# A change to a kernel

A Trainium2 kernel in raw Bass. Each change is traced through the code before it is run; then its result is given, and at the end why.

## The inputs

From the reference program:

~~~python
kernel_name = 'mk_vit_tower_d1_tok_img256_r4_719273'
~~~

The reference program's inputs, by name, type and shape:

~~~text
x: float32 [64, 1, 84, 84]
L0_tok_W: float32 [7, 64]
L0_tok_b: float32 [64]
L0_attn_Q: float32 [8, 32, 64]
L0_attn_K: float32 [8, 32, 64]
L0_attn_VO: float32 [8, 64, 64]
L0_ffn_gamma: float32 [64]
L0_ffn_beta: float32 [64]
L0_ffn_Wr: float32 [64, 8]
L0_ffn_br: float32 [8]
L0_ffn_W1: float32 [8, 64, 128]
L0_ffn_b1: float32 [8, 128]
L0_ffn_W2: float32 [8, 128, 64]
L0_ffn_b2: float32 [8, 64]
~~~

## The kernel

This version passes the check below. Parts that the changes do not touch are left out, as marked.

~~~python
import concourse.bass as bass
from concourse import mybir
from contextlib import ExitStack
F32 = mybir.dt.float32
F32R = mybir.dt.float32r
BF16 = mybir.dt.bfloat16
ALU = mybir.AluOpType
ACT = mybir.ActivationFunctionType
AX = mybir.AxisListType
IMGS, PX, T, D = 64, 84, 64, 64
GRID = 8
HEADS, R = 8, 32
EXPERTS, HID = 8, 128
HALVES, PAIRS = 2, 16
NPAIR = HALVES * PAIRS
GP = 4
GCOL = GP * 2 * T
NG = NPAIR // GP
TOK = IMGS * T
MAPS = 7
FROWS = 64
QCOL = 512
NQ = TOK // (2 * QCOL)
EPS = 1e-5
BIG = -3.0e38
MAGIC = 0x5F3759DF
I32 = mybir.dt.int32
BUSY = (3, 10, 9, 9)
X_BANKS = (0, 1, 2, 3, 5, 6, 7, 5)
def vit_block(nc, x, tok_w, tok_b, wq, wk, wvo, gamma, beta, wr, br, w1, b1, w2, b2,
              ops_c, square_c, pick_c, out):
    ctx = ExitStack()
    with ctx:
        def sb(name, shape, dt=F32):
            return ctx.enter_context(nc.sbuf_tensor(name, shape, dt))
        def sem(name):
            return ctx.enter_context(nc.semaphore(name))
# ... lines 38 to 70 left out
        xT = sb("xT", [128, TOK], F32R)
        xfT = sb("xfT", [128, TOK], F32R)
        mean = sb("mean", [128, 8 * NQ])
        var = sb("var", [128, 8 * NQ])
# ... lines 75 to 90 left out
        rs = sb("rs", [128, 2, HEADS])
        oT = sb("oT", [128, NPAIR * T])
        w1_s = sb("w1_s", [128, EXPERTS * HID])
        w1a = sb("w1a", [128, EXPERTS * HID], F32R)
        w1b = sb("w1b", [128, EXPERTS * HID], F32R)
        b1_s = sb("b1_s", [HID, EXPERTS])
        b1f = sb("b1f", [HID, EXPERTS])
        w2_s = sb("w2_s", [HID, EXPERTS, D])
        b2_s = sb("b2_s", [24, D])
        b2r = sb("b2r", [24, D])
        b2p = sb("b2p", [24, 3, D], BF16)
        wr_s = sb("wr_s", [128, EXPERTS])
        wrab = sb("wrab", [128, 2 * EXPERTS], F32R)
        br_s = sb("br_s", [128, EXPERTS])
        brf = sb("brf", [128, EXPERTS])
        lg = sb("lg", [128, 16, EXPERTS])
        lg2 = sb("lg2", [128, 16, EXPERTS])
        oh1 = sb("oh1", [128, 16, EXPERTS])
        oh2 = sb("oh2", [128, 16, EXPERTS])
        ca = sb("ca", [128, 16, EXPERTS])
        top1 = sb("top1", [128, 16])
        top2 = sb("top2", [128, 16])
        at = sb("at", [128, 16])
        lead = sb("lead", [128, 2, 16])
        g1 = sb("g1", [128, 16])
        g2 = sb("g2", [128, 16])
        gp = sb("gp", [128, 16, 3, EXPERTS], BF16)
        gT = sb("gT", [24, TOK], BF16)
        gTs = sb("gTs", [24, 2 * QCOL], BF16)
        banks = ctx.enter_context(nc.psum_tensor("banks", [128, 8, 512], F32))
        ps = [banks[:, b, :] for b in range(8)]
        VPB, TB, OB, SIDE = ps[4], ps[5], ps[6], ps[7]
        YB = ps[6]
        ld_x = [sem(f"ld_x{c}") for c in range(4)]
        ld_row, ld_con, ld_tok, ld_att, ld_ffn, ld_ffp = (sem(n) for n in ("ld_row", "ld_con", "ld_tok", "ld_att", "ld_ffn", "ld_ffp"))
        busy_sb = sem("busy_sb")
        zeroed, consts, wtok_sb, wprep, bias_mm, bias_sb = (sem(n) for n in ("zeroed", "consts", "wtok_sb", "wprep", "bias_mm", "bias_sb"))
        t0_mm, t0_act, t0_dve, t1_mm, t1_act, t1_dve = (sem(n) for n in ("t0_mm", "t0_act", "t0_dve", "t1_mm", "t1_act", "t1_dve"))
        ft_mm, ft_sb, mean_mm, h_mm, h_sb = (sem(n) for n in ("ft_mm", "ft_sb", "mean_mm", "h_mm", "h_sb"))
        qk_mm, qk_half, qk_sb = sem("qk_mm"), sem("qk_half"), sem("qk_sb")
        dve_step = sem("dve_step")
        centred, squared, normed, part1, part2 = (sem(n) for n in ("centred", "squared", "normed", "part1", "part2"))
        xt_mm, xt_act, xt_dve = sem("xt_mm"), sem("xt_act"), sem("xt_dve")
        x_mm, x_sb, prep_mm, prep_sb = sem("x_mm"), sem("x_sb"), sem("prep_mm"), sem("prep_sb")
        s_mm, mx_done, s_sub, e_done, sm_done, r_done, p_norm = (sem(n) for n in (
            "s_mm", "mx_done", "s_sub", "e_done", "sm_done", "r_done", "p_norm"))
        t_mm, t_sb, v_mm, v_sb, o_mm, o_sb = (sem(n) for n in ("t_mm", "t_sb", "v_mm", "v_sb", "o_mm", "o_sb"))
        side_mm, side_free = sem("side_mm"), sem("side_free")
        join_mm, join_sb, mean_sb, lg_sb, pool_step = (sem(n) for n in ("join_mm", "join_sb", "mean_sb", "lg_sb", "pool_step"))
        rstd_sb, gates_mm, gates_sb = sem("rstd_sb"), sem("gates_mm"), sem("gates_sb")
        lead_v, lead_t, gate_sp = sem("lead_v"), sem("lead_t"), sem("gate_sp")
        gts_sb, u_mm, g_mm, hid_sb, hw_sb, y_mm, y_sb, yt_mm, h_out, stored = (sem(n) for n in (
            "gts_sb", "u_mm", "g_mm", "hid_sb", "hw_sb", "y_mm", "y_sb", "yt_mm", "h_out", "stored"))
        block = ctx.enter_context(nc.Block())
        def halfs(t, f):
            return t[:, 2 * f:2 * f + 2].rearrange("p k a j e -> p (k a j) e")
        def centre(engine, f):
            c = slice(16 * f, 16 * f + 16)
            return engine.tensor_tensor(halfs(xc, f), halfs(h, f), mean[:, c].unsqueeze(2).to_broadcast([128, 16, D]), ALU.subtract)
        def apply(engine, f):
            c = slice(16 * f, 16 * f + 16)
            return engine.tensor_tensor(halfs(sq, f), halfs(xc, f), rstd[:, c].unsqueeze(2).to_broadcast([128, 16, D]), ALU.mult)
        def second_part(engine, f):
            c = slice(16 * f, 16 * f + 16)
            return engine.tensor_tensor(x12[:, c, 1, :], halfs(sq, f), x12[:, c, 0, :], ALU.subtract)
        def gates(engine, link, f):
            up = lambda ap: ap.unsqueeze(2).to_broadcast([128, 16, EXPERTS])
            engine.wait_ge(lead_t, f + 1)
            engine.tensor_scalar(g1[:, :], lead[:, 1, :], 0.5, 0.5, ALU.mult, ALU.add)
            link(engine.tensor_scalar(g2[:, :], lead[:, 1, :], -0.5, 0.5, ALU.mult, ALU.add))
            engine.tensor_tensor(oh1[:, :, :], oh1[:, :, :], up(g1[:, :]), ALU.mult)
            link(engine.tensor_tensor(oh2[:, :, :], oh2[:, :, :], up(g2[:, :]), ALU.mult))
            link(engine.tensor_tensor(oh1[:, :, :], oh1[:, :, :], oh2[:, :, :], ALU.add))
        def gate_parts(engine, link):
            link(engine.tensor_copy(gp[:, :, 0, :], oh1[:, :, :]))
            link(engine.tensor_tensor(oh2[:, :, :], oh1[:, :, :], gp[:, :, 0, :], ALU.subtract))
            link(engine.tensor_copy(gp[:, :, 1, :], oh2[:, :, :]))
            engine.tensor_tensor(gp[:, :, 2, :], oh2[:, :, :], gp[:, :, 1, :], ALU.subtract).then_inc(gate_sp, 1)
        def attention(slot, side):
            with slot.engine.Fori(0, NG // 4) as i:
                for q in range(2):
                    for p in range(GP):
                        slot(i * 2 + q, q, p, i * (2 * GP) + (q * GP + p), 2)
            for g in range(NG // 2, NG):
                for p in range(GP):
                    slot(g, g % 2, p, g * GP + p, min(2, NG - 1 - g))
                    side(0, (g - NG // 2) * GP + p)
        def feed_forward(step, side, before_loop=lambda: None):
            for k in range(NQ // 2):
                step(k, lambda n: side(1, 8 * k + n))
            before_loop()
            with step.engine.Fori(NQ // 2, NQ) as k:
                step(k, lambda n: None)
        def on(engine):
            def mark(f):
                f.engine = engine
                return f
            return mark
# ... lines 189 to 206 left out
        def _(pool):
# ... lines 208 to 222 left out
            steps = [0]
            def link(ins):
                steps[0] += 1
                ins.then_inc(pool_step, 1)
                pool.wait_ge(pool_step, steps[0])
            pool.wait_ge(ld_ffn, 16 * 4)
            pool.tensor_copy(pick[:, :, :], pick_f[:, :, :]).then_inc(wprep, 1)
            pool.wait_ge(ld_ffp, 16 * 11)
            link(pool.tensor_copy(b2p[:, 0, :], b2_s[:, :]))
            link(pool.tensor_tensor(b2r[:, :], b2_s[:, :], b2p[:, 0, :], ALU.subtract))
            link(pool.tensor_copy(b2p[:, 1, :], b2r[:, :]))
            pool.tensor_tensor(b2p[:, 2, :], b2r[:, :], b2p[:, 1, :], ALU.subtract).then_inc(wprep, 1)
            pool.wait_ge(mean_sb, 1)
            pool.wait_ge(h_sb, 2)
            centre(pool, 1).then_inc(centred, 1)
            def norm(n, b):
                pool.wait_ge(r_done, n + 1)
                pool.tensor_tensor(
                    pn[:, b, :].rearrange("p (q o u) -> p o q u", o=2, u=T),
                    ex[:, b, :].rearrange("p (o q u) -> p o q u", o=2, u=T),
                    rs[:, b, :].rearrange("p (o q) -> p o q", o=2).unsqueeze(3).to_broadcast([128, 2, 4, T]),
                    ALU.mult).then_inc(p_norm, 1)
            norm(0, 0)
            @on(pool)
            def slot(g, gb, p, n, left):
                if p < GP - 1 or left >= 1:
                    norm(n + 1, (p + 1) % 2)
# ... lines 250 to 259 left out
        def _(act):
# ... lines 261 to 267 left out
            for c in (1, 3):
                act.wait_ge(t0_mm, c + 1)
                act.activation(t0[:, 4 * c:4 * c + 4, :].rearrange("p m w -> p (m w)"), ps[c][:, 0:4 * PX], ACT.Copy).then_inc(t0_act, 1)
            for c in (1, 3):
                act.wait_ge(t1_mm, c + 1)
                act.activation(t1[:, :, 4 * c:4 * c + 4, :].rearrange("w r m i -> w m r i"),
                               ps[4 + c][0:PX, :].rearrange("w (m r i) -> w m r i", m=4, i=GRID), ACT.Copy).then_inc(t1_act, 1)
            def residual(f):
                for a in range(2):
                    act.wait_ge(h_mm, 2 * f + a + 1)
                    if f == 0:
                        act.wait_ge(centred, a + 1)
                    act.activation(h[:, 2 * f:2 * f + 2, a, :, :], ps[2 + 2 * f + a][:, :].rearrange("p (q j e) -> p q j e", q=2, e=D),
                                   ACT.Copy).then_inc(h_sb, 1)
            def squares(f, count):
                act.wait_ge(centred, count)
                act.activation(halfs(sq, f), halfs(xc, f), ACT.Square).then_inc(squared, 1)
            def first_part(f, count):
                act.wait_ge(normed, count)
                act.activation(x12[:, 16 * f:16 * f + 16, 0, :].bitcast(F32R), halfs(sq, f), ACT.Copy).then_inc(part1, 1)
            def xt_out(c):
                act.wait_ge(xt_mm, c + 1)
                f, q, a = c // 4, (c // 2) % 2, c % 2
                act.activation(
                    xT[:, :].rearrange("p (f m a j i) -> p f a j m i", f=2, m=PAIRS, a=2, i=GRID)[:, f, a, 4 * q:4 * q + 4],
                    ps[X_BANKS[c]][:, :].rearrange("p (j m i) -> p j m i", j=4, i=GRID), ACT.Copy).then_inc(xt_act, 1)
            squares(0, 2)
            residual(1)
            residual(0)
            act.wait_ge(qk_mm, 1)
            act.activation(qk1[:, :], ps[6][:, :], ACT.Copy, scale=1.0 / 8.0).then_inc(qk_half, 1)
            squares(1, 3)
            first_part(0, 1)
            xt_out(1)
            xt_out(3)
            def x_twice(g, gb):
                act.wait_ge(x_mm, g + 1)
                act.activation(xd[:, gb, :], SIDE[:, :], ACT.Copy).then_inc(x_sb, 1)
            def prep(k, gb, q, bank=VPB):
                act.wait_ge(prep_mm, k + 1)
                act.activation(gq[:, gb, q, :], bank[:, :], ACT.Copy).then_inc(prep_sb, 1)
            def exps(n, b):
                act.wait_ge(s_sub, n + 1)
                act.activation(ex[:, b, :], sc[:, b, :], ACT.Exp).then_inc(e_done, 1)
            def values(n, b):
                act.wait_ge(v_mm, n + 1)
                act.activation(vv[:, b].rearrange("p a q e -> p (a q e)"), VPB[:, :], ACT.Copy).then_inc(v_sb, 1)
            x_twice(0, 0)
            for k in range(6):
# ... lines 317 to 325 left out
            def slot(g, gb, p, n, left):
                act.wait_ge(t_mm, n + 1)
                act.activation(pT[:, p % 2, :], TB[:, :], ACT.Copy).then_inc(t_sb, 1)
                if p == 0 and left >= 1:
                    x_twice(g + 1, 1 - gb)
                if p < GP - 1 or left >= 1:
                    values(n + 1, (p + 1) % 2)
                if isinstance(n, int):
                    between(0, n - NPAIR // 2)
                if p < 2 and left >= 1:
                    prep(n + 6, 1 - gb, p + 2)
                if p >= 2 and left >= 2:
                    prep(n + 6, gb, p - 2)
                if p < 2 or left >= 1:
                    exps(n + 2, p % 2)
                if p == GP - 1:
                    act.wait_ge(o_mm, g + 1)
                    act.activation(
                        oT[:, :].rearrange("p (j c) -> p j c", j=GRID)[:, :, bass.ds(g * (GP * GRID), GP * GRID)].rearrange("p j (m i) -> p j m i", i=GRID),
                        OB[:, 0:GP * T].rearrange("p (m j i) -> p j m i", m=GP, j=GRID), ACT.Copy).then_inc(o_sb, 1)
            def input_out(f, c):
                act.wait_ge(side_mm, 6 * f + 1 + c)
                act.activation(xfT[:, f * 2048 + c * 512:f * 2048 + c * 512 + 512], SIDE[:, :], ACT.Copy).then_inc(side_free, 1)
            def lead_out(f):
                act.wait_ge(lead_v, f + 1)
                act.activation(lead[:, 1, :], lead[:, 0, :], ACT.Tanh, scale=0.5).then_inc(lead_t, 1)
            def gates_out(f):
                act.wait_ge(side_mm, 6 * f + 6)
                act.activation(gT[:, f * 2048:f * 2048 + 1024], SIDE[0:24, :].bitcast(BF16), ACT.Copy).then_inc(side_free, 1)
            def side(f, step):
                if step == (2, 1)[f]:
                    squares(f, 4 + f)
                if f == 1 and step == 5:
                    first_part(1, 4)
                first = (6, 7)[f]
                if first <= step < first + 4:
                    input_out(f, step - first)
                if f == 1 and step == 13:
                    lead_out(1)
                if f == 0 and step == 14:
                    gates_out(0)
                if f == 0 and step == 15:
                    units(0, 0)
                if f == 1 and step == 15:
                    gates_out(1)
            def between(f, step):
                if step == 5:
                    first_part(0, 3)
                if step == 13:
                    lead_out(0)
            def units(k, n):
                for a in range(2):
                    b = 2 * (n % 2) + a
                    act.wait_ge(u_mm, k * 16 + (2 * n + a + 1))
                    act.activation(hid[:, b, :], ps[b][:, :], ACT.Gelu, bias=b1f[:, n:n + 1]).then_inc(hid_sb, 1)
            attention(slot, side)
            @on(act)
            def step(k, side):
                for n in range(EXPERTS):
                    if n or not (isinstance(k, int) and k == 0):
                        units(k, n)
                    side(n)
                act.wait_ge(y_mm, k * 8 + 8)
                act.activation(yT[:, :], YB[:, :], ACT.Copy).then_inc(y_sb, 1)
            feed_forward(step, side)
        @block.vector
        def _(dve):
            steps = [0]
            def link(ins):
                steps[0] += 1
                ins.then_inc(dve_step, 1)
                dve.wait_ge(dve_step, steps[0])
            def rsqrt(y, v, half_v, t, first, last):
                if first == 0:
                    dve.tensor_scalar(half_v, v, -0.5, None, ALU.mult)
                    link(dve.tensor_scalar(y.bitcast(I32), v.bitcast(I32), 1, None, ALU.logical_shift_right))
                    link(dve.tensor_scalar(y.bitcast(I32), y.bitcast(I32), -1.0, float(MAGIC), ALU.mult, ALU.add))
                for _ in range(first, last):
                    link(dve.tensor_tensor(t, y, y, ALU.mult))
                    link(dve.tensor_tensor(t, t, half_v, ALU.mult))
                    link(dve.scalar_tensor_tensor(y, t, 1.5, y, op0=ALU.add, op1=ALU.mult))
            def weights(part):
                if part == 0:
                    dve.wait_ge(ld_ffn, 16 * 4)
                    dve.wait_ge(ld_ffp, 16 * 11)
                    link(dve.tensor_scalar(w1a[:, :], w1_s[:, :], gam[:, :], None, ALU.mult))
                    dve.scalar_tensor_tensor(w1b[:, :], w1_s[:, :], gam[:, :], w1a[:, :].bitcast(F32),
                                             op0=ALU.mult, op1=ALU.subtract).then_inc(wprep, 1)
                if part == 1:
                    link(dve.tensor_scalar(wrab[:, 0:EXPERTS], wr_s[:, :], gam[:, :], None, ALU.mult))
                    dve.scalar_tensor_tensor(wrab[:, EXPERTS:2 * EXPERTS], wr_s[:, :], gam[:, :], wrab[:, 0:EXPERTS].bitcast(F32),
                                             op0=ALU.mult, op1=ALU.subtract).then_inc(wprep, 1)
                if part == 2:
                    dve.wait_ge(bias_mm, 1)
                    dve.tensor_tensor(b1f[:, :], b1_s[:, :], ps[7][:, 128:136], ALU.add).then_inc(bias_sb, 1)
                    dve.tensor_tensor(brf[:, :], br_s[:, :], ps[7][:, 136:144], ALU.add).then_inc(bias_sb, 1)
            dve.memset(busy[:, :], 1.0).then_inc(busy_sb, 1)
            dve.wait_ge(ld_con, 16)
            dve.tensor_copy(identb[:, :], ident[:, :]).then_inc(consts, 1)
            dve.tensor_copy(fold[:, :], fold_f[:, :]).then_inc(consts, 1)
            dve.wait_ge(ld_tok, 64)
            link(dve.reduce_sum(wavg[:, :], wrep[:, :], axis=AX.X))
            link(dve.tensor_scalar(wavg[:, :], wavg[:, :], 1.0 / D, None, ALU.mult))
            dve.tensor_scalar(wmean[:, :], mask[:, :], wavg[:, :], None, ALU.mult).then_inc(wtok_sb, 1)
            dve.tensor_tensor(wtok[:, :, :], wrep[:, :].unsqueeze(1).to_broadcast([128, GRID, D]),
                              mask[:, :].unsqueeze(2).to_broadcast([128, GRID, D]), ALU.mult).then_inc(wtok_sb, 1)
            for c in (0, 2):
                dve.wait_ge(t0_mm, c + 1)
                dve.tensor_copy(t0[:, 4 * c:4 * c + 4, :].rearrange("p m w -> p (m w)"), ps[c][:, 0:4 * PX]).then_inc(t0_dve, 1)
            for c in (0, 2):
# ... lines 436 to 446 left out
            for a in range(2):
                    dve.wait_ge(h_mm, a + 1)
                    for q in range(2):
                        k = q
                        ins = dve.tensor_tensor(
                            xc[:, k, a, :, :], ps[2 + a][:, 256 * q:256 * q + 256].rearrange("p (j e) -> p j e", j=4),
                            mean[:, 8 * k + 4 * a:8 * k + 4 * a + 4].unsqueeze(2).to_broadcast([128, 4, D]), ALU.subtract)
                    ins.then_inc(centred, 1)
            def scale(f, count, one_eps, eps):
                c = slice(16 * f, 16 * f + 16)
                dve.wait_ge(squared, count)
                link(dve.reduce_sum(var[:, c], halfs(sq, f), axis=AX.X))
                link(dve.tensor_scalar(var[:, c], var[:, c], one_eps / D, eps, ALU.mult, ALU.add))
            def newton(f, first=0, last=3):
                c = slice(16 * f, 16 * f + 16)
                rsqrt(rstd[:, c], var[:, c], hvar[:, c], tmp[:, c], first, last)
            def xt_out(c):
                dve.wait_ge(xt_mm, c + 1)
                f, q, a = c // 4, (c // 2) % 2, c % 2
                dve.tensor_copy(
                    xT[:, :].rearrange("p (f m a j i) -> p f a j m i", f=2, m=PAIRS, a=2, i=GRID)[:, f, a, 4 * q:4 * q + 4],
                    ps[X_BANKS[c]][:, :].rearrange("p (j m i) -> p j m i", j=4, i=GRID)).then_inc(xt_dve, 1)
# ... lines 469 to 475 left out
            dve.scalar_tensor_tensor(qk2[:, :], ps[6][:, :], 1.0 / 8.0, qk1[:, :].bitcast(F32),
                                     op0=ALU.mult, op1=ALU.subtract).then_inc(qk_sb, 1)
            xt_out(0)
            xt_out(2)
            weights(2)
            newton(1)
            apply(dve, 1).then_inc(normed, 1)
            def less_max(n, b):
                dve.wait_ge(s_mm, n + 1)
                raw = banks[:, 2 * b:2 * b + 2, 0:256].rearrange("p o (q u) -> p o q u", u=T)
                peak = mx[:, b, :].rearrange("p (o q) -> p o q", o=2)
                dve.reduce_max(peak, raw, axis=AX.X).then_inc(mx_done, 1)
                dve.wait_ge(mx_done, n + 1)
                dve.tensor_tensor(sc[:, b, :].rearrange("p (o q u) -> p o q u", o=2, u=T), raw,
                                  peak.unsqueeze(3).to_broadcast([128, 2, 4, T]), ALU.subtract).then_inc(s_sub, 1)
            def sums(n, b):
                dve.wait_ge(e_done, n + 1)
                dve.reduce_sum(sm[:, b, :], ex[:, b, :].rearrange("p (h u) -> p h u", u=T), axis=AX.X).then_inc(sm_done, 1)
                dve.wait_ge(sm_done, n + 1)
                dve.reciprocal(rs[:, b, :], sm[:, b, :]).then_inc(r_done, 1)
# ... lines 496 to 503 left out
            def slot(g, gb, p, n, left):
                if p < GP - 1 or left >= 1:
                    sums(n + 1, (p + 1) % 2)
                if isinstance(n, int):
                    between(n - NPAIR // 2)
                if p < 2 or left >= 1:
                    less_max(n + 2, p % 2)
            def largest(src, onehot, top):
                link(dve.reduce_max(top[:, :], src[:, :, :], axis=AX.X))
                link(dve.tensor_tensor(onehot[:, :, :], src[:, :, :], top[:, :].unsqueeze(2).to_broadcast([128, 16, EXPERTS]), ALU.is_equal))
            def first_of(onehot):
                link(dve.tensor_tensor(ca[:, :, :], onehot[:, :, :], rev[:, :].unsqueeze(1).to_broadcast([128, 16, EXPERTS]), ALU.mult))
                link(dve.reduce_max(at[:, :], ca[:, :, :], axis=AX.X))
                link(dve.tensor_tensor(onehot[:, :, :], ca[:, :, :], at[:, :].unsqueeze(2).to_broadcast([128, 16, EXPERTS]), ALU.is_equal))
            def join(f, q):
                k = 2 * f + q
                bank = SIDE if f == 0 else ps[4 + q]
                dve.wait_ge(join_mm, k + 1)
                hk = h[:, k].rearrange("p a j e -> p j a e")
                dve.tensor_tensor(hk, hk, bank[:, :].rearrange("p (j a e) -> p j a e", j=4, e=D), ALU.add).then_inc(join_sb, 1)
            def means(f):
                c = slice(16 * f, 16 * f + 16)
                dve.wait_ge(join_sb, 2 * f + 2)
                link(dve.reduce_sum(mean[:, c], halfs(h, f), axis=AX.X))
                dve.tensor_scalar(mean[:, c], mean[:, c], 1.0 / D, None, ALU.mult).then_inc(mean_sb, 1)
            def gates_out(f):
                dve.wait_ge(gates_mm, f + 1)
                dve.tensor_copy(gT[:, f * 2048 + 1024:f * 2048 + 2048], (YB, SIDE)[f][0:24, :].bitcast(BF16)).then_inc(gates_sb, 1)
            def variance(f):
                scale(f, 3 + f, 1.0 + EPS, EPS * EPS)
            def top_one(f):
                dve.wait_ge(side_mm, 6 * f + 5)
                E3 = [128, 16, EXPERTS]
                two = SIDE[:, 0:256].rearrange("p (s c n) -> p s c n", c=2, n=EXPERTS)
                link(dve.tensor_tensor(lg[:, :, :], two[:, :, 0, :], brf[:, :].unsqueeze(1).to_broadcast(E3), ALU.add))
                dve.tensor_tensor(lg[:, :, :], lg[:, :, :], two[:, :, 1, :], ALU.add).then_inc(lg_sb, 1)
                dve.wait_ge(lg_sb, f + 1)
                largest(lg, oh1, top1)
            def top_two():
                link(dve.scalar_tensor_tensor(lg2[:, :, :], oh1[:, :, :], BIG, lg[:, :, :], op0=ALU.mult, op1=ALU.add))
                largest(lg2, oh2, top2)
            def lead_of():
                first_of(oh2)
                dve.tensor_tensor(lead[:, 0, :], top1[:, :], top2[:, :], ALU.subtract).then_inc(lead_v, 1)
            def between(step):
                if step == 1:
                    join(0, 1)
                if step == 2:
                    dve.wait_ge(mean_sb, 2)
                    centre(dve, 0).then_inc(centred, 1)
                if step == 3:
                    variance(0)
# ... lines 556 to 558 left out
                    top_one(0)
                if step == 12:
                    top_two()
                if step == 14:
                    gate_parts(dve, link)
            def side(f, step):
                if f == 0:
                    if step == 0:
                        join(0, 0)
                    if step == 1:
                        means(0)
                    if step == 3:
                        newton(0, 0, 1)
                    if step == 4:
                        apply(dve, 0).then_inc(normed, 1)
                    if step == 5:
                        dve.wait_ge(part1, 3)
                        second_part(dve, 0).then_inc(part2, 1)
                    if step in (7, 8):
                        weights(step - 7)
                    if step == 11:
                        first_of(oh1)
                    if step == 12:
                        lead_of()
                    if step == 13:
                        gates(dve, link, 0)
                else:
                    if step == 1:
                        variance(1)
                    if step == 2:
                        newton(1, 0, 1)
                    if step == 3:
                        newton(1, 1, 3)
                        dve.sem_inc(rstd_sb, 1)
                    if step == 11:
                        top_one(1)
                        first_of(oh1)
                    if step == 12:
                        top_two()
                        lead_of()
            attention(slot, side)
            def result(k, done):
                dve.wait_ge(yt_mm, done)
                hk = h[:, :, :, :, :].rearrange("p k a j e -> p (k a j e)")[:, bass.ds(k * 512, 512)].rearrange(
                    "p (a j e) -> p j a e", a=2, e=D)
                dve.tensor_tensor(hk, hk, ps[7][:, :].rearrange("p (j a e) -> p j a e", j=4, e=D), ALU.add).then_inc(h_out, 1)
            def stage(k):
                dve.tensor_copy(gTs[:, :], gT[:, bass.ds(k * (2 * QCOL), 2 * QCOL)]).then_inc(gts_sb, 1)
            dve.wait_ge(side_free, 5)
            stage(0)
            join(1, 0)
# ... lines 610 to 613 left out
            def step(k, side):
                if not (isinstance(k, int) and k == 0):
                    dve.wait_ge(y_mm, k * 8)
                    if isinstance(k, int):
                        dve.wait_ge(gates_sb, 1)
                    stage(k)
                for n in range(EXPERTS):
                    for a in range(2):
# ... lines 622 to 624 left out
                        if n >= 2:
                            dve.wait_ge(y_mm, k * 8 + (n - 1))
                        dve.tensor_tensor(hw[:, b, :], hid[:, b, :], ps[4 + a][:, :], ALU.mult).then_inc(hw_sb, 1)
                    if n == 0 and not (isinstance(k, int) and k == 0):
                        result(k - 1, k)
                    side(n)
            def second_gates():
                gates_out(1)
                dve.wait_ge(side_free, 10)
                dve.wait_ge(gates_sb, 2)
            feed_forward(step, side, second_gates)
            result(NQ - 1, NQ)
        @block.tensor
        def _(pe):
            def keep_busy(count, bank=ps[7]):
                for _ in range(count):
                    pe.matmul(bank[:, :], busy[:, :], busy[:, :].unsqueeze(1).to_broadcast([128, 4, 128]), start=True, stop=True)
            pe.wait_ge(busy_sb, 1)
            pe.wait_ge(ld_row, 16)
            for c in range(4):
# ... lines 645 to 667 left out
            for m in range(4):
                f, a = m // 2, m % 2
                last = pe.matmul(ps[6 * f][:, 8 * a:8 * a + 8], feat[64 * f:64 * f + 64, 128 * a:128 * a + 128],
                                 wmean[64 * f:64 * f + 64, :], start=True, stop=True)
            last.then_inc(mean_mm, 1)
            for m in range(4):
                f, a = m // 2, m % 2
                pe.matmul(ps[2 + m][:, :], feat[64 * f:64 * f + 64, 128 * a:128 * a + 128],
                          wtok[64 * f:64 * f + 64, :, :].rearrange("k j e -> k (j e)"), start=True, stop=True).then_inc(h_mm, 1)
            pe.wait_ge(ld_att, 80)
            pe.wait_ge(mean_sb, 1)
            for hd in range(HEADS):
                last = pe.matmul(ps[6][:, hd * D:(hd + 1) * D], k_s[:, hd, :, :], q_s[:, hd, :], start=True, stop=True)
            last.then_inc(qk_mm, 1)
            keep_busy(BUSY[1])
            pe.wait_ge(ld_ffn, 16 * 4)
            pe.wait_ge(ld_ffp, 16 * 11)
            for n in range(EXPERTS):
                pe.matmul(ps[7][:, 128 + n:129 + n], w1_s[0:D, n * HID:(n + 1) * HID], bet[0:D, :], start=True, stop=True)
            pe.matmul(ps[7][:, 136:144], bet[0:D, :].to_broadcast([D, 128]), wr_s[0:D, :], start=True, stop=True).then_inc(bias_mm, 1)
            def x_turned(c):
                bank = ps[X_BANKS[c]]
                for j in range(4):
                    last = pe.transpose(bank[:, 128 * j:128 * j + 128], x12[:, 4 * c + j, :, :].rearrange("p a e -> p (a e)"), ident[:, :])
                last.then_inc(xt_mm, 1)
            pe.wait_ge(h_sb, 4)
# ... lines 694 to 700 left out
            def x_twice(g):
                pe.matmul(SIDE[:, :], fold[:, :], xT[:, bass.ds(g * GCOL, GCOL)], start=True, stop=True).then_inc(x_mm, 1)
            def prep(g, q, bank=VPB):
                cols = xT[:, bass.ds(g * GCOL, GCOL)]
                w = slice(128 * q, 128 * q + 128)
                pe.matmul(bank[:, :], qk1[:, w], cols, start=True, stop=False)
                pe.matmul(bank[:, :], qk2[:, w], cols, start=False, stop=True).then_inc(prep_mm, 1)
            def scores(n, gb, p, b):
                for o, a in ((0, 0), (1, 1), (1, 0), (0, 1)):
                    t0 = 128 * p + 64 * a
                    last = pe.matmul(banks[64 * a:64 * a + 64, 2 * b + o, 0:256], xd[64 * o:64 * o + 64, gb, t0:t0 + 64],
                                     gq[64 * o:64 * o + 64, gb, :, t0:t0 + 64], start=True, stop=True)
                last.then_inc(s_mm, 1)
            def values(n, gb, p):
                for a in range(2):
                    for o in range(2):
                        t0 = 128 * p + 64 * a
                        last = pe.matmul(VPB[64 * o:64 * o + 64, 256 * a:256 * a + 256], xd[64 * o:64 * o + 64, gb, t0:t0 + 64],
                                         vo[64 * o:64 * o + 64, :, :].rearrange("p q e -> p (q e)"), start=True, stop=True)
                last.then_inc(v_mm, 1)
            pe.wait_ge(bias_sb, 2)
# ... lines 722 to 742 left out
            def slot(g, gb, p, n, left):
                total = NPAIR
                if isinstance(n, int):
                    pe.wait_ge(prep_sb, min(n + 6, total))
                else:
                    pe.wait_ge(prep_sb, n + 6)
                if p == 2 and left >= 1:
                    pe.wait_ge(x_sb, g + 2)
                pe.wait_ge(v_sb, n + 1)
# ... lines 752 to 754 left out
                last.then_inc(t_mm, 1)
                if isinstance(n, int) and n == NPAIR // 2 + 1:
                    outputs(0, 1)
                if p == 0 and left >= 1:
                    if isinstance(n, int) and n > NPAIR // 2:
                        pe.wait_ge(join_sb, 2)
                        if n - NPAIR // 2 == 8:
                            pe.wait_ge(side_free, 2)
                    x_twice(g + 1)
                if p < GP - 1:
                    values(n + 1, gb, p + 1)
                elif left >= 1:
                    values(n + 1, 1 - gb, 0)
                if p < 2:
                    scores(n + 2, gb, p + 2, p % 2)
                elif left >= 1:
                    scores(n + 2, 1 - gb, p - 2, p % 2)
                if (p < 2 and left >= 1) or left >= 2:
                    pe.wait_ge(v_sb, n + 2)
                    prep(g + 1 if p < 2 else g + 2, (p + 2) % 4)
                pe.wait_ge(t_sb, n + 1)
                for q in range(4):
                    for a in range(2):
                        last = pe.matmul(OB[64 * a:64 * a + 64, T * p:T * p + T], vv[:, p % 2, a, q, :],
                                         pT[:, p % 2, 128 * q + 64 * a:128 * q + 64 * a + 64], start=q == 0, stop=q == 3)
                if p == GP - 1:
                    last.then_inc(o_mm, 1)
            def outputs(f, q):
                if f == 0 and q == 0:
                    pe.wait_ge(x_sb, NG // 2 + 2)
                if q == 0:
                    pe.wait_ge(o_sb, 4 * f + 4)
                if f == 0 and q == 1:
                    pe.wait_ge(join_sb, 1)
                bank = SIDE if f == 0 else ps[4 + q]
                for j in range(4):
                    c = 256 * (4 * q + j) + 128 * f
                    last = pe.transpose(bank[:, 128 * j:128 * j + 128], oT[:, c:c + 128], ident[:, :])
                last.then_inc(join_mm, 1)
            def gates_turned(f, c):
                bank = YB if f == 0 and c == 1 else SIDE
                if c == 0:
                    pe.wait_ge(gate_sp, f + 1)
                    pe.wait_ge(lg_sb, f + 1)
                elif f == 1:
                    pe.wait_ge(side_free, 10)
                for s in range(8):
                    last = pe.transpose(bank[0:24, :].bitcast(BF16)[:, 128 * s:128 * s + 128],
                                        gp[:, 8 * c + s, :, :].rearrange("p c n -> p (c n)"), identb[:, :])
                last.then_inc((side_mm, gates_mm)[c], 1)
            def input_turned(f, c):
                if c == 0:
                    pe.wait_ge(part2, 3 + f)
                if f == 0 and c == 2:
                    pe.wait_ge(x_sb, NG)
                if f == 1 and c == 2:
                    pe.wait_ge(h_out, 1)
                if 5 * f + c:
                    pe.wait_ge(side_free, 5 * f + c)
                for j in range(4):
                    last = pe.transpose(SIDE[:, 128 * j:128 * j + 128],
                                        x12[:, 16 * f + 4 * c + j, :, :].rearrange("p a e -> p (a e)"), ident[:, :])
                last.then_inc(side_mm, 1)
            def logits(f):
                if f == 0:
                    pe.wait_ge(wprep, 4)
                pe.wait_ge(side_free, 5 * f + 4)
                for s in range(16):
                    t = f * 2048 + 128 * s
                    last = pe.matmul(SIDE[:, 16 * s:16 * s + 16], xfT[:, t:t + 128], wrab[:, :], start=True, stop=True)
                last.then_inc(side_mm, 1)
            def hidden(k, n):
                for a in range(2):
                    b = 2 * (n % 2) + a
                    if n >= 2:
                        pe.wait_ge(hid_sb, k * 16 + (2 * (n - 2) + a + 1))
                    cols = xfT[:, bass.ds(k * (2 * QCOL) + a * QCOL, QCOL)]
                    pe.matmul(ps[b][:, :], w1a[:, n * HID:(n + 1) * HID], cols, start=True, stop=False)
                    pe.matmul(ps[b][:, :], w1b[:, n * HID:(n + 1) * HID], cols, start=False, stop=True).then_inc(u_mm, 1)
            def side(f, step):
                if f == 0 and step == 0:
                    outputs(0, 0)
                if 6 <= step < 10:
                    input_turned(f, step - 6)
                if step == 10:
                    logits(f)
                if f == 0 and step == 14:
                    gates_turned(0, 0)
                if f == 0 and step >= 14:
                    hidden(0, step - 14)
                if f == 1 and step == 14:
                    gates_turned(1, 0)
            attention(slot, side)
            @on(pe)
            def step(k, side):
                def spread(n):
                    for a in range(2):
                        if n >= 1:
                            pe.wait_ge(hw_sb, k * 16 + (2 * (n - 1) + a + 1))
                        pe.matmul(ps[4 + a][:, :], pick[:, n, :], gTs[:, a * QCOL:(a + 1) * QCOL], start=True, stop=True).then_inc(g_mm, 1)
                first = isinstance(k, int) and k == 0
                if not first:
                    hidden(k, 0)
                pe.wait_ge(gts_sb, k + 1)
                if first:
                    pe.wait_ge(join_sb, 4)
                spread(0)
                if first:
                    pe.wait_ge(gates_sb, 1)
                else:
                    hidden(k, 1)
                    turned(k)
# ... lines 867 to 881 left out
            def turned(done):
                pe.wait_ge(y_sb, done)
                if isinstance(done, int) and done == 1:
                    pe.wait_ge(side_free, 7)
                for j in range(4):
                    last = pe.transpose(ps[7][:, 128 * j:128 * j + 128], yT[:, 128 * j:128 * j + 128], ident[:, :])
                last.then_inc(yt_mm, 1)
# ... lines 889 to 893 left out
def _half_size(n):
    import numpy as np
    lo, hi = np.zeros((n // 2, n)), np.zeros((n // 2, n))
    for i in range(n // 2):
        lo[i, 2 * i] = lo[i, 2 * i + 1] = hi[i, 2 * i] = 0.7071067811865476
        hi[i, 2 * i + 1] = -0.7071067811865476
    return lo, hi
def _resize(n, m):
    import numpy as np
    at = (np.arange(m) + 0.5) * n / m - 0.5
    w = np.maximum(0.0, 1.0 - np.abs(at[:, None] - np.arange(n)[None]) * m / n)
    return w / w.sum(1, keepdims=True)
def _constants():
    import numpy as np
# ... lines 908 to 920 left out
    rev = np.tile(EXPERTS - np.arange(EXPERTS), (128, 1))
    fold = np.tile(np.eye(D), (2, 2))
    mask, one = np.zeros((2, FROWS, GRID)), np.zeros((2, FROWS, 1))
    mask[:, :MAPS * GRID] = np.tile(np.eye(GRID), (MAPS, 1))
# ... lines 925 to 931 left out
_INS = ['x', 'L0_tok_W', 'L0_tok_b', 'L0_attn_Q', 'L0_attn_K', 'L0_attn_VO', 'L0_ffn_gamma', 'L0_ffn_beta', 'L0_ffn_Wr',
        'L0_ffn_br', 'L0_ffn_W1', 'L0_ffn_b1', 'L0_ffn_W2', 'L0_ffn_b2']
_CONST = ['ops', 'square', 'pick']
def kernel(**inputs):
# ... lines 936 to 942 left out
    for name, a in given:
        arrays[f"in_{name}_dram"] = a
        args.append(nc.dram_tensor(f"in_{name}_dram", a.shape, _mybir.dt.from_np(a.dtype), kind="ExternalInput").ap())
    args.append(nc.dram_tensor("out_dram", (IMGS, T, D), _mybir.dt.float32, kind="ExternalOutput").ap())
# ... lines 947 to 950 left out
~~~

## The check

Each version is built for the chip and then run in the instruction-level simulator with its race detector on. The run must end, and the outputs must be finite and agree with the reference within bounds. A version can fail by a data race, a semaphore race, a deadlock, NaN or inf, wrong values, a read of memory that it has not written, or a refusal by the build. The simulator fills memory that was never written with NaN and refuses most reads of bytes that still belong to an earlier tile.

## Change 1, to the kernel above

~~~diff
--- before.py
+++ after.py
@@ -108,6 +108,7 @@
         oh1 = sb("oh1", [128, 16, EXPERTS])
         oh2 = sb("oh2", [128, 16, EXPERTS])
         ca = sb("ca", [128, 16, EXPERTS])
+        lp = sb("lp", [128, 256])
         top1 = sb("top1", [128, 16])
         top2 = sb("top2", [128, 16])
         at = sb("at", [128, 16])
@@ -123,7 +124,7 @@
         YB = ps[6]
         ld_x = [sem(f"ld_x{c}") for c in range(4)]
         ld_row, ld_con, ld_tok, ld_att, ld_ffn, ld_ffp = (sem(n) for n in ("ld_row", "ld_con", "ld_tok", "ld_att", "ld_ffn", "ld_ffp"))
-        busy_sb = sem("busy_sb")
+        busy_sb, lp_mm, lp_sb = sem("busy_sb"), sem("lp_mm"), sem("lp_sb")
         zeroed, consts, wtok_sb, wprep, bias_mm, bias_sb = (sem(n) for n in ("zeroed", "consts", "wtok_sb", "wprep", "bias_mm", "bias_sb"))
         t0_mm, t0_act, t0_dve, t1_mm, t1_act, t1_dve = (sem(n) for n in ("t0_mm", "t0_act", "t0_dve", "t1_mm", "t1_act", "t1_dve"))
         ft_mm, ft_sb, mean_mm, h_mm, h_sb = (sem(n) for n in ("ft_mm", "ft_sb", "mean_mm", "h_mm", "h_sb"))
@@ -344,13 +345,13 @@
                         oT[:, :].rearrange("p (j c) -> p j c", j=GRID)[:, :, bass.ds(g * (GP * GRID), GP * GRID)].rearrange("p j (m i) -> p j m i", i=GRID),
                         OB[:, 0:GP * T].rearrange("p (m j i) -> p j m i", m=GP, j=GRID), ACT.Copy).then_inc(o_sb, 1)
             def input_out(f, c):
-                act.wait_ge(side_mm, 6 * f + 1 + c)
+                act.wait_ge(side_mm, 5 * f + 1 + c)
                 act.activation(xfT[:, f * 2048 + c * 512:f * 2048 + c * 512 + 512], SIDE[:, :], ACT.Copy).then_inc(side_free, 1)
             def lead_out(f):
                 act.wait_ge(lead_v, f + 1)
                 act.activation(lead[:, 1, :], lead[:, 0, :], ACT.Tanh, scale=0.5).then_inc(lead_t, 1)
             def gates_out(f):
-                act.wait_ge(side_mm, 6 * f + 6)
+                act.wait_ge(side_mm, 6 * f + 5)
                 act.activation(gT[:, f * 2048:f * 2048 + 1024], SIDE[0:24, :].bitcast(BF16), ACT.Copy).then_inc(side_free, 1)
             def side(f, step):
                 if step == (2, 1)[f]:
@@ -360,6 +361,9 @@
                 first = (6, 7)[f]
                 if first <= step < first + 4:
                     input_out(f, step - first)
+                if f == 0 and step == 10:
+                    act.wait_ge(lp_mm, 1)
+                    act.activation(lp[:, :], OB[:, 256:512], ACT.Copy).then_inc(lp_sb, 1)
                 if f == 1 and step == 13:
                     lead_out(1)
                 if f == 0 and step == 14:
@@ -532,9 +536,12 @@
             def variance(f):
                 scale(f, 3 + f, 1.0 + EPS, EPS * EPS)
             def top_one(f):
-                dve.wait_ge(side_mm, 6 * f + 5)
+                if f == 0:
+                    dve.wait_ge(lp_sb, 1)
+                else:
+                    dve.wait_ge(side_mm, 5 + 5)
                 E3 = [128, 16, EXPERTS]
-                two = SIDE[:, 0:256].rearrange("p (s c n) -> p s c n", c=2, n=EXPERTS)
+                two = (lp[:, :], SIDE[:, 0:256])[f].rearrange("p (s c n) -> p s c n", c=2, n=EXPERTS)
                 link(dve.tensor_tensor(lg[:, :, :], two[:, :, 0, :], brf[:, :].unsqueeze(1).to_broadcast(E3), ALU.add))
                 dve.tensor_tensor(lg[:, :, :], lg[:, :, :], two[:, :, 1, :], ALU.add).then_inc(lg_sb, 1)
                 dve.wait_ge(lg_sb, f + 1)
@@ -815,14 +822,17 @@
                     last = pe.transpose(SIDE[:, 128 * j:128 * j + 128],
                                         x12[:, 16 * f + 4 * c + j, :, :].rearrange("p a e -> p (a e)"), ident[:, :])
                 last.then_inc(side_mm, 1)
-            def logits(f):
-                if f == 0:
+            def logits(f, first, last):
+                bank = OB[:, 256:512] if f == 0 else SIDE[:, 0:256]
+                if first == 0:
                     pe.wait_ge(wprep, 4)
-                pe.wait_ge(side_free, 5 * f + 4)
-                for s in range(16):
+                for s in range(first, last):
+                    if s % 4 == 0:
+                        pe.wait_ge(side_free, (4 + f) * f + s // 4 + 1)
                     t = f * 2048 + 128 * s
-                    last = pe.matmul(SIDE[:, 16 * s:16 * s + 16], xfT[:, t:t + 128], wrab[:, :], start=True, stop=True)
-                last.then_inc(side_mm, 1)
+                    ins = pe.matmul(bank[:, 16 * s:16 * s + 16], xfT[:, t:t + 128], wrab[:, :], start=True, stop=True)
+                if last == 16:
+                    ins.then_inc((lp_mm, side_mm)[f], 1)
             def hidden(k, n):
                 for a in range(2):
                     b = 2 * (n % 2) + a
@@ -836,8 +846,10 @@
                     outputs(0, 0)
                 if 6 <= step < 10:
                     input_turned(f, step - 6)
-                if step == 10:
-                    logits(f)
+                if f == 0 and 7 <= step < 11:
+                    logits(0, 4 * step - 28, 4 * step - 24)
+                if f == 1 and step == 10:
+                    logits(1, 0, 16)
                 if f == 0 and step == 14:
                     gates_turned(0, 0)
                 if f == 0 and step >= 14:
~~~

### Trace

1. Hunks in order.
- New SBUF tensor `lp` [128, 256] F32, 1 KiB per partition.
- New semaphores `lp_mm` and `lp_sb`.
- ScalarE: `input_out` waits `side_mm` at 5f+1+c, and `gates_out` at 6f+5.
- ScalarE `side(0, 10)` waits `lp_mm` 1, then copies `OB[:, 256:512]` (bank 6) to `lp` and increments `lp_sb`.
- VectorE `top_one`: f=0 waits `lp_sb` 1 and reads `lp`; f=1 waits `side_mm` 10 and reads SIDE.
- TensorE `logits(f, first, last)`: f=0 writes bank 6 columns 256 and up, f=1 writes SIDE. It waits `wprep` 4 when `first == 0`, and `side_free` at (4+f)f+s//4+1 when s%4 is 0. The last piece increments `lp_mm` or `side_mm`.
- TensorE `side`: f=0 runs four logits at each of steps 7 to 10; f=1 runs all sixteen at step 10.

2. `side_mm` recount. For f=0, `input_turned` gives 1 to 4, logits now gives none, and `gates_turned(0, 0)` gives 5. For f=1, inputs give 6 to 9, logits 10, gates 11. The waits are 1..4, 5, 6..9, `5 + 5` = 10 and 6+5 = 11. Every number matches its producer.

3. `side_free` recount. ScalarE increments 1..4 through `input_out(0, c)`, 5 through `gates_out(0)`, 6..9 through `input_out(1, c)` and 10 through `gates_out(1)`. For f=0 the logits waits are 1, 2, 3, 4. Piece s=0..3 reads xfT columns 0:512, which `input_out(0, 0)` wrote before its increment to 1, so the xfT reads are covered. For f=1 the waits are 6, 7, 8, 9 at s=0, 4, 8, 12, and the xfT reads are covered there too.

4. Operands. The ScalarE copy reads PSUM fp32 and writes SBUF fp32. The matmul output is 16 fp32 columns inside one bank, and the last piece ends at 256+256 = 512. `(lp[:, :], SIDE[:, 0:256])[f]` gives two [128, 256] shapes. All sixteen pieces write `OB[:, 256:512]` on 128 partitions before `lp_mm`, so the copy reads nothing unwritten. These are legal.

5. The `first == 0` wait moves from step 10 to step 7 for f=0. Which instructions raise `wprep` to 4? Pool raises it twice: after the `pick` copy and after `b2p[:, 2, :]`. VectorE raises it once in `weights(0)` and once in `weights(1)`. The sum is 4, equal to the threshold, so `weights(1)` is needed.

6. Where does VectorE run `weights(1)`? `if step in (7, 8): weights(step - 7)` puts part 0 in `side(0, 7)` and part 1 in `side(0, 8)`. `attention` calls `slot(g, g % 2, p, g * GP + p, ...)` and only then `side(0, (g - NG // 2) * GP + p)`. With NG = 8, step 7 is g=5, p=3, n=23, and step 8 is g=6, p=0, n=24. VectorE must therefore finish slot 24 before `weights(1)`.

7. Does slot 24 on VectorE need anything from TensorE after `side(0, 7)`? It first runs `sums(25, 1)`, which waits `e_done` 26. That comes from ScalarE `exps(25)` in slot 23. ScalarE slot 23 needs:
- `t_mm` 24, from TensorE slot 23;
- `v_mm` 25, from `values(24)` in slot 23;
- `prep_mm` for g+2 = 7, issued in slot 23 since left = 2;
- `s_sub` 26, from VectorE `less_max(25)` in slot 23, fed by TensorE `scores(25)` in slot 23;
- `o_mm` 6, from slot 23.
TensorE has issued all of those before its `side(0, 7)`, so `sums(25)` goes through.

8. Next in VectorE slot 24, p = 0 < 2, so `less_max(n + 2, p % 2)` is `less_max(26, 0)`. Its first line is `dve.wait_ge(s_mm, n + 1)`, i.e. `s_mm` >= 27. TensorE slot n issues `scores(n + 2)`, so after slot 23 the last increment is from `scores(25)` and `s_mm` is 26. Value 27 needs `scores(26)`, which stands in TensorE slot 24.

9. Can TensorE reach slot 24? In `side(0, 7)` it runs `input_turned(0, 1)`, which waits `side_free` 1 and is met by ScalarE step 6. Then comes `logits(0, 0, 4)`, and `first == 0` gives `pe.wait_ge(wprep, 4)`. At that time `wprep` is at most 3: Pool's two and `weights(0)`. TensorE waits for `weights(1)`, VectorE waits in `less_max(26)` for `scores(26)`, and `scores(26)` is behind TensorE's wait in the same instruction stream. That closes a cycle.

10. Could an unseen line break the cycle? Part of VectorE's `between` is left out, but it cannot move the printed `less_max(26)` behind `side(0, 8)`. A left-out extra `wprep` increment could only matter if the old threshold of 4 had not stood for all four printed producers; nothing printed suggests one. At the old place, step 10, VectorE could pass slots 24 and 25 because TensorE kept issuing scores, so the old wait had no such cycle.

11. Bank 6, had the wait been met. At step 7, TensorE has just incremented `o_mm` to 6, and ScalarE then reads `OB[:, 0:GP * T]`. `logits(0, 0, 4)` waits only `side_free` 1, from ScalarE step 6, so its write to bank 6 is unordered with that read. The Trainium skill's PSUM page says that different columns of the same bank and quadrant still collide. At step 10 the copy to `lp` likewise has no visible wait against slot 27's OB matmuls; lines 752 to 754 are left out. The step 7 write is never reached, because it follows the blocked wait.

12. SIDE at f=1. `input_turned(1, 3)` at step 9 has waited `side_free` 8. `logits(1, 0, 16)` then waits 6, 7, 8, all already met, so s=0..11 write SIDE columns 0:192 while `input_out(1, 3)`, at ScalarE step 10, may still read SIDE. Waits on `hid_sb` for units up to (1, 2) would not cover it, since that copy comes after them. This is a second race, much later in the run.

13. Accumulation bits in bank 6. The `start=True` logits clear bits of the whole bank, but the OB groups for each p open and close inside one slot, before `side`. No sum is lost.

14. Weighing. The wait for `wprep` 4 at step 7 against `weights(1)` at step 8 is met first and holds on every schedule. The bank 6 and SIDE races lie behind it. The forecast is a deadlock of TensorE and VectorE, with ScalarE and Pool starving after them.

Verdict before the run: it deadlocks (chance of passing: 2 in 100).

### Result

The version deadlocked.

~~~text
DeadlockException: Deadlock detected!
simulate(): machine quiescent with 41 timeline(s) still parked — deadlock:
  core 0 I-1031: parked on SemWait { wait: SyncWait { sync_type: semaphore, id: 146, ant_name: Some("s_mm"), wait_mode: sem_ge_imm, wait_value: Some(27), wait_reg: None }, receive_overhead_ns: 7 }
  core 0 I-171: parked on SemWait { wait: SyncWait { sync_type: semaphore, id: 151, ant_name: Some("r_done"), wait_mode: sem_ge_imm, wait_value: Some(27), wait_reg: None }, receive_overhead_ns: 35 }
[cut]
~~~

## Trying a fix

Step 9 found the cycle: I-1031, `s_mm` 27, is VectorE's `less_max(26)`; I-171, `r_done` 27, is Pool's `norm(26)` starving behind it. The cut message hides TensorE's `wprep` wait. `weights(1)` must precede slot 24; the races of steps 11 (OB) and 12 need waits too.

~~~diff
--- before.py
+++ after.py
@@ -582,6 +582,6 @@
                         dve.wait_ge(part1, 3)
                         second_part(dve, 0).then_inc(part2, 1)
-                    if step in (7, 8):
-                        weights(step - 7)
+                    if step in (6, 7):
+                        weights(step - 6)
                     if step == 11:
                         first_of(oh1)
@@ -827,7 +827,8 @@
                 if first == 0:
                     pe.wait_ge(wprep, 4)
+                    pe.wait_ge(o_sb, 6)
                 for s in range(first, last):
                     if s % 4 == 0:
-                        pe.wait_ge(side_free, (4 + f) * f + s // 4 + 1)
+                        pe.wait_ge(side_free, 9 if f else s // 4 + 1)
                     t = f * 2048 + 128 * s
                     ins = pe.matmul(bank[:, 16 * s:16 * s + 16], xfT[:, t:t + 128], wrab[:, :], start=True, stop=True)
~~~

VectorE reaches `weights(1)` after slot 23, whose inputs TensorE has issued. `o_sb` 6 comes from ScalarE slot 23, before bank 6 is written; `side_free` 9 protects SIDE. The `lp` copy precedes `t_sb` 28, which TensorE awaits before slot 27's OB matmuls. The remaining risk is the left-out step of `top_one(0)`: it would deadlock in slot 26, but slot 27 is likely. Passing is expected. Chance of passing: 85 in 100.

The patched version passed the check.

The run in the simulator ended with no deadlock and no reported race; no chip ran it. The patch cures the fault and keeps the interleaved logits. It gives up the early start at f=1 and holds the first bank 6 piece behind `o_sb` 6; no run tested these two hunks alone. "`weights(1)` must precede slot 24" is too strong: a `wprep` wait behind `scores(26)` would also break the cycle. The forecast's slot for `top_one(0)` was a guess at left-out lines.

## Why change 1 failed

The deciding rule comes from the code: a wait must not precede, on its engine, the work that its producer needs. Before the change the `wprep` wait stood at step 10, behind slots 24 to 26 and their scores, so VectorE could reach `weights(1)`. A chip would hang too, since each engine runs its own instruction stream and the Trainium skill's hang page names unsatisfiable semaphore waits as a cause.

The trace in hindsight. The forecast was right, for the right cause. Steps 5 to 9 decided it.

Step 11 is false in one part: "no visible wait against slot 27's OB matmuls". TensorE slot 27 waits `t_sb` 28 before them, and ScalarE raises it only after the `lp` copy.

The other race of step 11 follows from the code but was never reached: the step 7 logits against the ScalarE `OB` read of slot 23. The patched version orders them by `o_sb` 6. From step 8 on no further wait is needed, because slot 24's `t_sb` 25 already follows that read. Step 12's SIDE race, also not reached, rests in part on the left-out lines in which TensorE's `step` calls `side`; the wait for `side_free` 9 up front closes it.

Steps 5 and 10 rested on there being no other `wprep` producer in left-out lines; the results agree with that count.

To carry over. When work with a semaphore wait moves earlier on one engine, find the slot in which the producer of the last needed count runs, and check that nothing before it on that engine needs, directly or through another engine, work that stands behind the moved wait.
